# A change to a kernel

A Trainium2 kernel in raw Bass. Each change is traced through the code before it is run; then its result is given, and at the end why.

## The inputs

From the reference program:

~~~python
kernel_name = 'mk_conv_attn_hybrid_d2_conv_nhwc1024_r4_ac42e3'
~~~

The reference program's inputs, by name, type and shape:

~~~text
x: float32 [16, 16, 16, 256]
L0_conv_t: float32 [16]
L0_conv_weights1: float32 [16, 16, 16, 2]
L0_conv_ke_weights: float32 [4, 8, 32]
L0_conv_ke_bias: float32 [1, 1, 32]
L1_attn_W_q: float32 [256, 256]
L1_attn_W_k: float32 [256, 256]
L1_attn_W_v: float32 [256, 256]
L1_attn_W_o: float32 [256, 256]
L1_ffn_router_w: float32 [256, 8]
L1_ffn_w_fc: float32 [8, 256, 1024]
L1_ffn_w_proj: float32 [8, 1024, 256]
~~~

## The kernel

This version passes the check below. Parts that the changes do not touch are left out, as marked.

~~~python
from contextlib import ExitStack
import numpy as np
import concourse.bass as bass
from concourse import mybir
F32 = mybir.dt.float32
BF16 = mybir.dt.bfloat16
F32R = mybir.dt.float32r
I32 = mybir.dt.int32
ALU = mybir.AluOpType
ACT = mybir.ActivationFunctionType
AX_X = mybir.AxisListType.X
P = 128
B, HT, WI, D = 16, 16, 16, 256
TOK = B * HT * WI
SEQ = HT * WI
NT = TOK // P
DH = D // P
MODES = 16
MC = 2 * MODES
NG = WI * MC // P
HEADS, MIDCH = 4, 32
CHUNKS = 4
CB = B // CHUNKS
CT = CB * DH
GN_EPS, LN_EPS = 1e-5, 1e-5
E, DFF = 8, 1024
FC = DFF // P
PICKS = 2
PAIRS = B // 2
EARLY_PAIRS = PAIRS - 2
PT = NT // PAIRS
WHERE = 64
GS = 256
GROUPS = (TOK * PICKS - E) // GS + E
ROW_W, ROW_ID = D, D + E
ROW = D + E + 1
REGION = TOK + GS
LATE = 3
LATE_BEHIND = 3, 5, 7
assert LATE_BEHIND[-1] < TOK // GS
IDLE_ROW = E * REGION
MASKED = -2.0 ** 100
MAGIC = 1.5 * 2.0 ** 23
TWO_PI = 2.0 * np.pi
PI_LOW = 3.1415925
def two_pi_parts():
    parts, rest = [], TWO_PI
    for _ in range(3):
        step = 2.0 ** (np.floor(np.log2(rest)) - 8)
        parts.append(float(np.floor(rest / step) * step))
        rest -= parts[-1]
    return parts + [float(np.float32(rest))]
TIME_PARTS = (P, P, 3, HT)
CONV_PARTS = (NG * WI * 2, NG * WI * 2, 3 * MC, DH * MC, P, 2)
ATTN_PARTS = (P, P, 2 * P, 2 * PT * E, DH * E)
def split(a, parts):
    ends = np.cumsum(parts)
    return [a[:, int(end - n):int(end)] for end, n in zip(ends, parts)]
def constants():
    l = np.arange(D)
    x = np.arange(MODES)
    angle = 2 * np.pi * np.outer(l, x) / D
    dft = np.stack([np.cos(angle), -np.sin(angle)], axis=-1).reshape(D, MC)
    weight = np.where(x == 0, 1.0, 2.0)[:, None] / D
    idft = np.stack([np.cos(angle.T) * weight, -np.sin(angle.T) * weight], axis=1).reshape(MC, D)
    same_mode = np.repeat(np.repeat(np.eye(MODES), 2, 0), 2, 1)
    c, c2 = np.arange(MC)[:, None] % 2, np.arange(MC)[None, :] % 2
    sign_r = np.where((c == 1) & (c2 == 0), -1.0, 1.0)
    sign_i = np.where((c == 0) & (c2 == 1), 1.0, -1.0)
    masks = np.stack([same_mode * sign_r, same_mode * sign_i, same_mode * (c == 0)], axis=1)
    masks = np.tile(masks, (4, 1, 1))
# ... lines 72 to 76 left out
    angles = np.stack([np.tile(freqs, 2), np.repeat([1.0, 0.0], half), np.repeat([0.0, 1.0], half)], axis=1)
# ... lines 78 to 81 left out
    experts = np.stack([np.tile(E - np.arange(E), (P, PT, 1)), np.tile(REGION * np.arange(E), (P, PT, 1))], axis=1)
    counting = np.stack([np.triu(np.ones((P, P)), 1), np.ones((P, P))], axis=1)
    numbers = np.broadcast_to(np.arange(GROUPS)[None, :, None], (P, GROUPS, E))
    return {
        "dft": dft.astype(f), "masks": masks.astype(f), "group": np.kron(np.eye(P // 8), np.full((8, 8), 1 / 8)).astype(f),
        "angles": angles.astype(f), "causal": causal.astype(f), "counting": counting.astype(f), "experts": experts.astype(f),
        "ident": np.eye(P, dtype=f), "idft": idft.astype(f), "fill": fill, "ids": ids, "numbers": numbers.astype(f),
    }
def hybrid_block(nc, x_tok_d, x_ch_d, time_in_d, conv_in_d, w_in_d, attn_in_d, w_ffn_d, c_ident_d, c_idft_d, c_fill_d,
                 c_ids_d, c_numbers_d, out_d, slots_d):
    with ExitStack() as ctx:
        start = -(-nc.sbuf_base // 32) * 32
        ctx.enter_context(nc.sbuf_tensor("arena", [P, nc.sbuf_usable_end - start - 64], mybir.dt.uint8))
        filled = {}
        def place(area, name, shape, dt=F32):
            at = filled.setdefault(area, AREAS[area][0])
            size = -(-int(np.prod(shape[1:])) * 4 // 32) * 32
            assert at + size <= AREAS[area][1], (area, name)
            filled[area] = at + size
            return nc.alloc_sbuf_tensor_at(name, shape, dt, offset=start + at)
        EXPERT = (DH * DFF + FC * D) * 4
        SENT_BYTES = 6912
        end = (nc.sbuf_usable_end - start - 64) // 32 * 32
        weights_at = end - E * EXPERT
        AREAS = {
# ... lines 107 to 113 left out
        def at(name, shape, dt=F32):
            return place("attention", name, shape, dt)
        def cv(name, shape, dt=F32):
            return place("conv", name, shape, dt)
        def ff(name, shape, dt=F32):
            return place("ffn", name, shape, dt)
        def ps(name):
            return ctx.enter_context(nc.psum_tensor(name, [P, 512], F32))
        def sem(name):
            return ctx.enter_context(nc.semaphore(name))
# ... lines 124 to 134 left out
        mixr_w, mixi_w, masks, dft, group, bias = split(conv_in[:, :], CONV_PARTS)
        mixr_w, mixi_w = (a.rearrange("p (g o c) -> p g o c", g=NG, o=WI) for a in (mixr_w, mixi_w))
        masks = masks.rearrange("p (n m) -> p n m", n=3)
        dft = dft.rearrange("p (h m) -> p h m", h=DH)
        idft = cv("idft", [MC, D])
        w_in = cv("w_in", [P, 4, DH, D])
        wq, wk, wv, wo_t = (w_in[:, n] for n in range(4))
        mix_r = cv("mix_r", [P, NG, WI, MODES, 2])
        mix_i = cv("mix_i", [P, NG, WI, MODES, 2])
        mix_abs = cv("mix_abs", [P, WI, MODES, 2])
        sq = cv("sq", [P, NG * WI, 2])
        wsq = cv("wsq", [P, NG * WI])
        wabs = cv("wabs", [P, NG * WI])
        wabs_sum = cv("wabs_sum", [P, WI])
        ang = cv("ang", [MIDCH, 4, HT])
# ... lines 150 to 153 left out
        tabs = cv("tabs", [P, HT])
        inv = cv("inv", [P, NG * HT])
        gst = cv("gst", [P, CHUNKS, CT, 6])
        gmv = cv("gmv", [P, CHUNKS, CT, 2])
# ... lines 158 to 162 left out
        gnb = cv("gnb", [P, CHUNKS, CT])
        zr = at("zr", [P, NG, B, HT])
        zi = at("zi", [P, NG, B, HT])
        x = at("x", [P, NT, D])
        power = at("power", [P, 4])
# ... lines 168 to 173 left out
        ident_16 = at("ident_16", [P, P], BF16)
        spec_parts = at("spec_parts", [3 * MC, SEQ], F32R)
        idft_parts = at("idft_parts", [3 * MC, D], F32R)
        ids = place("sent", "ids", [P, NT], I32)
        fill = place("sent", "fill", [P, 2, ROW])
        spec = at("spec", [MC, TOK])
        qk_w = at("qk_w", [P, DH, D])
        vo_w = at("vo_w", [P, DH, D])
# ... lines 182 to 209 left out
        before = at("before", [P, PT, E])
# ... lines 211 to 231 left out
        psT1, psT2, psG, psV, psS, psP, psO, psI = banks = [ps(n) for n in (
            "psT1", "psT2", "psG", "psV", "psS", "psP", "psO", "psI")]
        ld_emb, ld_qkvo, ld_conv, ld_attn, ld_ident, ld_idft = (
            sem(n) for n in ("ld_emb", "ld_qkvo", "ld_conv", "ld_attn", "ld_ident", "ld_idft"))
        ld_x = [sem("ld_x_first"), sem("ld_x_rest")]
        ld_xc = [sem(f"ld_xc{c}") for c in range(CHUNKS)]
        emb_step, emb_ready, sin_ready, temb_mm, temb_step, temb_ready = (
            sem(n) for n in ("emb_step", "emb_ready", "sin_ready", "temb_mm", "temb_step", "temb_ready"))
        mix_built, wabs_step, wabs_ready, norm_mm, inv_step, inv_ready = (
            sem(n) for n in ("mix_built", "wabs_step", "wabs_ready", "norm_mm", "inv_step", "inv_ready"))
        qkvo_mm, qkvo_ready = sem("qkvo_mm"), sem("qkvo_ready")
        gn_step, gn_stats, gn_mm, gn_var, gn_sd, gn_rs, gn_done, gn_done_dve = (
            sem(n) for n in ("gn_step", "gn_stats", "gn_mm", "gn_var", "gn_sd", "gn_rs", "gn_done", "gn_done_dve"))
        dft_mm, z_ready, mix_mm, spec_ready = (sem(n) for n in ("dft_mm", "z_ready", "mix_mm", "spec_ready"))
        idft_step, idft_ready = sem("idft_step"), sem("idft_ready")
        spec_upper, spec_upper_act, idft_mm, x1_ready, xn_ready = (
            sem(n) for n in ("spec_upper", "spec_upper_act", "idft_mm", "x1_ready", "xn_ready"))
# ... lines 249 to 267 left out
        wabs_summed, exp_loaded = sem("wabs_summed"), sem("exp_loaded")
# ... lines 269 to 277 left out
        def gn_tile(c, n):
            at = (c * CB + n // DH) * SEQ
            return xc[:, n % DH, at:at + SEQ]
        def on(b):
            return not isinstance(b, int) or 0 <= b < B
        def later(b):
            return not isinstance(b, int) or b > 0
        def weights_in(eng, e):
            if e:
                eng.wait_ge(ld_w, 16 * e)
            eng.dma_start(w_ffn[:, (e + LATE) % E, :], w_ffn_d[e]).then_inc(ld_w, 16)
        def slots_there(eng):
            for half in range(2):
                eng.wait_ge(scattered[half], SENT * PAIRS)
            eng.wait_ge(filled_up, 16 * E)
        def load_group(eng, g):
            at_row = eng.value_load(table[0:1, 1, bass.ds(g, 1)], min_val=0, max_val=IDLE_ROW)
            eng.dma_start(xg[:, :, :], slots_d[bass.ds(at_row, GS)].rearrange("(s p) r -> p s r", p=P)).then_inc(xg_loaded, 16)
        def after_attention(eng):
            eng.wait_ge(x2_stored, 16 * (B + 1))
            eng.wait_ge(row_filled, B)
            eng.wait_ge(counts_mm, 1)
            eng.wait_ge(plan_ready, 2)
            eng.wait_ge(late_ready, 1)
        SENT = 16 * 2 * PICKS
        NORM_TILES = slice(0, 2), slice(2, 4)
        def slots_of(j):
            return slot_last if isinstance(j, int) and j == PAIRS - 1 else slot
        def g_on(g):
            return not isinstance(g, int) or 0 <= g < GROUPS
        def run_groups(eng, body):
            body(0, 0)
            pairs = (GROUPS - 2) // 2
            with eng.Fori(0, pairs) as i:
                body(i * 2 + 1, 1)
                body(i * 2 + 2, 0)
            for g in range(1 + 2 * pairs, GROUPS):
                body(g, g % 2)
        def on_pair(j):
            return not isinstance(j, int) or 0 <= j < PAIRS
        def run_attention(eng, body):
            for k in range(-1, 5):
                body(k, k % 2, (k - 4) // 2)
            with eng.Fori(0, (B - 8) // 2) as i:
                body(i * 2 + 5, 1, i)
                body(i * 2 + 6, 0, i + 1)
            for k in range(B - 3, B + 5):
                body(k, k % 2, (k - 4) // 2)
        block = ctx.enter_context(nc.Block())
        @block.sync
        def _(sp):
# ... lines 329 to 336 left out
            sp.dma_start(ident[:, :], c_ident_d).then_inc(ld_ident, 16)
            sp.dma_start(idft[:, :], c_idft_d).then_inc(ld_idft, 16)
            for n, at in enumerate((slice(0, NT // 4), slice(NT // 4, NT))):
                sp.dma_start(x[:, at, :], x_tok_d.rearrange("(n p) d -> p n d", p=P)[:, at, :]).then_inc(ld_x[n], 16)
# ... lines 341 to 345 left out
            sp.dma_start(out_d[TOK:TOK + GS].rearrange("(s p) d -> p s d", p=P), fill[:, :, 0:D]).then_inc(x2_stored, 16)
            sp.wait_ge(mix_mm, NG)
            sp.wait_ge(qkvo_mm, 2)
            sp.wait_ge(exp_loaded, 1)
# ... lines 350 to 358 left out
                at_row = sp.value_load(tail[0:1, e:e + 1], min_val=e * REGION, max_val=e * REGION + TOK)
                sp.dma_start(slots_d[bass.ds(at_row, GS)].rearrange("(s p) r -> p s r", p=P),
                             fill[:, :, :]).then_inc(filled_up, 16)
            after_attention(sp)
            slots_there(sp)
            sp.wait_ge(idle_stored, 16)
            sp.wait_ge(meta_read, 2)
            sp.wait_ge(xg_t_mm, 1)
            load_group(sp, 1)
            sp.wait_ge(late_ready, 1)
            for n in range(LATE):
                if n < LATE - 1:
                    behind = sp.value_load(late_need[0:1, n:n + 1], min_val=16, max_val=16 * LATE_BEHIND[n])
                    sp.wait_ge(xg_loaded, behind)
                    sp.sem_inc(sp_passed, 1)
                else:
                    sp.wait_ge(xg_loaded, 16 * LATE_BEHIND[n])
                weights_in(sp, E - LATE + n)
            sp.wait_ge(y_added, 32 * GROUPS)
        @block.gpsimd
        def _(pool):
            nc.gpsimd.memset(power[:, :], -0.5).then_inc(power_ready, 1)
            pool.wait_ge(power_ready, 1)
            pool.sem_inc(slots_complete, 1)
            pool.wait_ge(ld_conv, 16)
            for src, dst, m in ((mixr_w, mix_r, 0), (mixi_w, mix_i, 1)):
                for g in range(NG):
                    nc.gpsimd.tensor_tensor(
                        dst[:, g], src[:, g].unsqueeze(2).broadcast_to([P, WI, MODES, 2]),
                        masks[:, m].rearrange("p (a x c) -> p a x c", a=1, c=2).broadcast_to([P, WI, MODES, 2]),
                        ALU.mult).then_inc(mix_built, 1)
            pool.wait_ge(wabs_summed, 1)
            nc.gpsimd.tensor_tensor(
                mix_abs[:, :], wabs_sum[:, :].rearrange("p (o x c) -> p o x c", x=1, c=1).broadcast_to([P, WI, MODES, 2]),
                masks[:, 2].rearrange("p (a x c) -> p a x c", a=1, c=2).broadcast_to([P, WI, MODES, 2]),
                ALU.mult).then_inc(mix_built, 1)
            def gate():
                pool.sem_inc(pool_passed, 1)
            def rsqrt(b, norm):
                t = NORM_TILES[norm]
                pool.wait_ge(var_ready[norm], b + 1)
                nc.gpsimd.tensor_tensor(rs[:, t], rs[:, t], power[:, t], ALU.pow).then_inc(rs_ready[norm], 1)
            def split_spec(b):
                this = spec[:, bass.ds(b * SEQ, SEQ)]
                pool.wait_ge(idft_mm, b)
                gate()
                nc.gpsimd.tensor_copy(spec_parts[0:MC, :], this).then_inc(spec_upper, 1)
                pool.wait_ge(spec_upper, b + 1)
                gate()
                nc.gpsimd.tensor_tensor(spec_parts[2 * MC:, :], this, spec_parts[0:MC, :].bitcast(F32),
                                        ALU.subtract).then_inc(spec_lower, 1)
                pool.wait_ge(spec_lower, b + 1)
                gate()
            def scatter(b, half, j):
                pool.wait_ge(row_filled, b + 1)
                pool.wait_ge(weights_ready, j + 1)
                gate()
                tiles = slice(2 * half, 2 * half + 2)
                to = slots_of(j)
                nc.gpsimd.tensor_copy(row[half][:, :, ROW_W:ROW_W + E], weights[:, tiles, :]).then_inc(row_ready, 1)
                nc.gpsimd.tensor_copy(row[half][:, :, ROW_ID].bitcast(I32), ids[:, bass.ds(b * 2, 2)]).then_inc(row_ready, 1)
                pool.wait_ge(row_ready, b * 2 + 2)
                pool.wait_ge(slot_ready, j + 1)
                gate()
                for s in range(2):
                    t = 2 * half + s
                    for n in range(PICKS):
                        nc.gpsimd.indirect_dma_start(
                            slots_d, bass.IndirectOffsetOnAxis(ap=to[:, n, t:t + 1], axis=0), row[half][:, s, :],
                            None).then_inc(scattered[half], 16)
            def pool_slot(k, odd, j):
                if on(k + 1):
                    rsqrt(k + 1, 0)
                if on(k + 2):
                    split_spec(k + 2)
                if on(k - 1):
                    rsqrt(k - 1, 1)
                if on(k - 5):
                    scatter(k - 5, 0 if odd else 1, j if odd else j - 1)
            pool.wait_ge(ld_route, 16 * 2)
            run_attention(pool, pool_slot)
            def add(g):
                if later(g):
                    pool.wait_ge(y_added, g * 32)
                pool.wait_ge(meta_read, g * 2 + 2)
                gate()
                nc.gpsimd.tensor_copy(add_id[:, :], slot_id[:, bass.ds(g, 1), :]).then_inc(id_ready, 1)
                pool.wait_ge(y_ready, g * 2 + 2)
                pool.wait_ge(id_ready, g + 1)
                gate()
                for s in range(2):
                    nc.gpsimd.indirect_dma_start(
                        out_d, bass.IndirectOffsetOnAxis(ap=add_id[:, s:s + 1], axis=0), y[:, s, :], None,
                        compute_op=ALU.add).then_inc(y_added, 16)
            def proj_lower(g):
                e = pool.value_load(table[0:1, 0, bass.ds(g, 1)], min_val=0, max_val=E - 1)
                for a in range(2):
                    pool.wait_ge(pj_hi_ready, g * 2 + a + 1)
                    nc.gpsimd.tensor_tensor(
                        pj_lo[:, 4 * a:4 * a + 4, :],
                        w_ffn[:, bass.ds(e, 1), (2 + a) * DFF:(3 + a) * DFF].rearrange("p a (c d) -> p (a c) d", d=D),
                        pj_hi[:, 4 * a:4 * a + 4, :].bitcast(F32), ALU.subtract).then_inc(pj_lo_ready, 1)
            after_attention(pool)
            slots_there(pool)
            pool.sem_inc(slots_complete, 1)
            proj_lower(0)
            proj_lower(1)
            add(0)
            with pool.Fori(2, GROUPS) as g:
                proj_lower(g)
                add(g - 1)
            add(GROUPS - 1)
        @block.scalar
        def _(act):
# ... lines 473 to 491 left out
            def copy(out, src, done, **kw):
                nc.scalar.activation(out, src, ACT.Copy, **kw).then_inc(done, 1)
            def normed_in(b):
                act.wait_ge(t1_mm, b + 1)
                if later(b):
                    act.wait_ge(s_mm, b)
                copy(xn_t[:, :, :], psT1[:, :], xnt_ready)
            def keys_in(b):
                act.wait_ge(g_mm, b + 1)
                copy(g_t[:, :, :], psG[:, :], gt_ready, scale=float(D) ** -0.5)
            def router_in(b):
                act.wait_ge(t2_mm, b + 1)
                if later(b):
                    act.wait_ge(r_mm, b)
                copy(xn2_t[:, :, :], psT2[:, :], xn2t_ready)
            def keep(b):
                act.wait_ge(xn2_ready, b * 2 + 2)
                copy(xn2_kept[:, bass.ds(b * 2, 2), :], xn2[:, :, :], kept)
            def probs_out(b):
                act.wait_ge(pt_mm, b + 1)
                if later(b):
                    act.wait_ge(pv_mm, b)
                copy(p_t[:, :], psP[:, 0:3 * P], pt_ready)
            def values(b):
                act.wait_ge(v_mm, b + 1)
                if later(b):
                    act.wait_ge(pv_mm, b)
                copy(v_b[:, :, :], psV[:, :], v_ready)
            def pick_ratio(j):
                act.wait_ge(gap_ready, j + 1)
                if later(j):
                    act.wait_ge(weights_ready, j)
                nc.scalar.activation(ratio[:, :], gap[:, :], ACT.Exp).then_inc(ratio_ready, 1)
            def fill_row(b, half, j):
                act.wait_ge(kept, b + 1)
                if later(j):
                    act.wait_ge(scattered[half], j * SENT)
                copy(row[half][:, :, 0:D], xn2_kept[:, bass.ds(b * 2, 2), :], row_filled)
            def softmax(b):
                act.wait_ge(nmax_ready, b + 1)
                if later(b):
                    act.wait_ge(pt_mm, b)
                    act.wait_ge(rinv_ready, b)
                nc.scalar.activation(p_b[:, 0:P], psS[:, 0:P], ACT.Exp, bias=nmax[:, 0:1],
                                     accum_out=rsum[:, 0:1]).then_inc(probs_ready, 1)
                nc.scalar.activation(p_b[:, P:3 * P], psS[:, P:3 * P], ACT.Exp, bias=nmax[:, 1:2],
                                     accum_out=rsum[:, 1:2]).then_inc(probs_ready, 1)
            def upper_spec(b):
                act.wait_ge(idft_mm, b)
                copy(spec_parts[MC:2 * MC, :], spec[:, bass.ds(b * SEQ, SEQ)], spec_upper_act)
            def act_slot(k, odd, j):
                if on(k):
                    normed_in(k)
                if on(k - 1):
                    softmax(k - 1)
                if on(k - 2):
                    router_in(k - 2)
                if on(k - 1):
                    probs_out(k - 1)
                if on(k):
                    keys_in(k)
                if on(k - 2):
                    keep(k - 2)
                if on(k + 2):
                    upper_spec(k + 2)
                if odd and on_pair(j):
                    pick_ratio(j)
                if on(k):
                    values(k)
                if on(k - 5):
                    fill_row(k - 5, 0 if odd else 1, j if odd else j - 1)
            run_attention(act, act_slot)
            def expert_of(g):
                return act.value_load(table[0:1, 0, bass.ds(g, 1)], min_val=0, max_val=E - 1)
            def fc_upper(g, par):
                e = expert_of(g)
                landed = act.value_load(table[0:1, 2, bass.ds(g, 1)], min_val=16, max_val=16 * E)
                if not isinstance(g, int) or g > 1:
                    act.wait_ge(up_mm, g * 4 - 4)
                act.wait_ge(ld_w, landed)
                for a in range(DH):
                    copy(fc_hi[par][:, a, :], w_ffn[:, bass.ds(e, 1), a * DFF:(a + 1) * DFF].rearrange("p a f -> p (a f)"),
                         fc_hi_ready)
            def proj_upper(g, a):
                e = expert_of(g)
                if later(g):
                    act.wait_ge(down_mm, g * 2 + a - 1)
                copy(pj_hi[:, 4 * a:4 * a + 4, :],
                     w_ffn[:, bass.ds(e, 1), (2 + a) * DFF:(3 + a) * DFF].rearrange("p a (c d) -> p (a c) d", d=D),
                     pj_hi_ready)
            def x_upper(g):
                act.wait_ge(xg_t_mm, g + 1)
                if later(g):
                    act.wait_ge(up_mm, g * 4)
                copy(x_hi[:, :, :], psS[:, :], x_hi_ready)
            def gelu(g, c):
                act.wait_ge(up_mm, g * 4 + c + 1)
                if c >= 2 or later(g):
                    act.wait_ge(h_ready, g * 4 + c - 1)
                nc.scalar.activation(h[:, c % 2, :, :], banks[c][:, :], ACT.Gelu).then_inc(gelu_done, 1)
            def outputs(g):
                act.wait_ge(down_mm, g * 2 + 2)
                if later(g):
                    act.wait_ge(y_added, g * 32)
                for s, bank in enumerate((psP, psO)):
                    nc.scalar.activation(y[:, s, :], bank[:, 0:D], ACT.Copy,
                                         scale=slot_w[:, bass.ds(g, 1), s]).then_inc(y_ready, 1)
# ... lines 599 to 632 left out
        def _(dve):
            steps = [0]
            def link(ins):
                steps[0] += 1
                ins.then_inc(emb_step, 1)
                dve.wait_ge(emb_step, steps[0])
            v = nc.vector
            def alone(s, value):
                dve.wait_ge(s, value)
                dve.sem_inc(dve_passed, 1)
# ... lines 643 to 645 left out
            link(v.tensor_scalar(turns, a, 1 / TWO_PI, MAGIC, ALU.mult, ALU.add))
            link(v.tensor_scalar(turns, turns, MAGIC, None, ALU.subtract))
            for turn in two_pi_parts():
                link(v.scalar_tensor_tensor(a, turns, -turn, a, ALU.mult, ALU.add))
# ... lines 650 to 658 left out
            def time_weights():
                dve.wait_ge(temb_mm, 1)
                for c in range(2):
                    v.tensor_scalar(temb[:, c, :], psT1[:, c * HT:(c + 1) * HT], bias[:, c:c + 1], None,
                                    ALU.add).then_inc(temb_step, 1)
                dve.wait_ge(temb_step, 2)
                v.tensor_tensor(tsq[:, :, :], temb[:, :, :], temb[:, :, :], ALU.mult).then_inc(temb_step, 1)
                dve.wait_ge(temb_step, 3)
                v.tensor_tensor(tpow[:, :], tsq[:, 0, :], tsq[:, 1, :], ALU.add).then_inc(temb_step, 1)
            gn_steps = [0]
            def gn_link(ins):
                gn_steps[0] += 1
                ins.then_inc(gn_step, 1)
                dve.wait_ge(gn_step, gn_steps[0])
            def gn_statistics(c):
                dve.wait_ge(ld_xc[c], 16)
                for n in range(CT):
                    ins = v.bn_stats(gst[:, c, n, :], gn_tile(c, n))
                gn_link(ins)
            def gn_moments(c):
                for n in range(CT):
                    ins = v.bn_aggr(gmv[:, c, n, :], gst[:, c, n, :])
                gn_link(ins)
                mean, var = gmv[:, c, :, 0], gmv[:, c, :, 1]
                gn_link(v.tensor_tensor(gsq[:, c, :], mean, mean, ALU.mult))
                v.tensor_tensor(var, var, gsq[:, c, :], ALU.add).then_inc(gn_stats, 1)
            def gn_variance(c):
                dve.wait_ge(gn_mm, c + 1)
                gn_link(v.tensor_copy(ggm[:, c, :, :], psO[:, 0:2 * CT]))
                gn_link(v.tensor_tensor(gsq[:, c, :], ggm[:, c, :, 0], ggm[:, c, :, 0], ALU.mult))
                gn_link(v.tensor_tensor(gvar[:, c, :], ggm[:, c, :, 1], gsq[:, c, :], ALU.subtract))
                v.tensor_scalar(gvar[:, c, :], gvar[:, c, :], GN_EPS, None, ALU.add).then_inc(gn_var, 1)
            def gn_scale(c):
                dve.wait_ge(gn_sd, c + 1)
                gn_link(v.reciprocal(grs[:, c, :], gsd[:, c, :]))
                v.scalar_tensor_tensor(gnb[:, c, :], ggm[:, c, :, 0], -1.0, grs[:, c, :], ALU.mult, ALU.mult).then_inc(gn_rs, 1)
            gn_statistics(0)
            gn_moments(0)
            dve.wait_ge(wabs_ready, 1)
            v.tensor_reduce(wabs_sum[:, :], wabs[:, :].rearrange("p (g o) -> p o g", g=NG), AX_X, ALU.add).then_inc(wabs_summed, 1)
            time_weights()
            for c in range(1, CHUNKS):
                gn_statistics(c)
                gn_variance(c - 1)
                gn_moments(c)
                gn_scale(c - 1)
            gn_variance(CHUNKS - 1)
            dve.wait_ge(norm_mm, 1)
            v.tensor_scalar(inv[:, :], psI[:, 0:NG * HT], 1e-12, 1.0, ALU.add, ALU.max).then_inc(inv_step, 1)
            dve.wait_ge(inv_step, 1)
            v.reciprocal(inv[:, :], inv[:, :]).then_inc(inv_ready, 1)
            gn_scale(CHUNKS - 1)
            dve.wait_ge(gn_rs, CHUNKS)
            for n in range(CT // 2, CT):
                tile = gn_tile(CHUNKS - 1, n)
                v.tensor_scalar(tile, tile, ggm[:, CHUNKS - 1, n, 0:1], grs[:, CHUNKS - 1, n:n + 1], ALU.subtract,
                                ALU.mult).then_inc(gn_done_dve, 1)
            dve.wait_ge(ld_attn, 16)
            v.tensor_copy(causal_16[:, :], causal).then_inc(mask_ready, 1)
            v.tensor_copy(ident_16[:, :], ident_in).then_inc(mask_ready, 1)
            dve.wait_ge(ld_idft, 16)
            v.tensor_copy(idft_parts[0:MC, :], idft[:, :]).then_inc(idft_step, 1)
            v.tensor_copy(idft_parts[2 * MC:, :], idft[:, :]).then_inc(idft_ready, 1)
            dve.wait_ge(idft_step, 1)
            v.tensor_tensor(idft_parts[MC:2 * MC, :], idft[:, :], idft_parts[0:MC, :].bitcast(F32),
                            ALU.subtract).then_inc(idft_ready, 1)
            for g in range(NG):
                dve.wait_ge(dft_mm, g + 1)
                for z, c in ((zr, 0), (zi, 1)):
                    v.tensor_tensor(z[:, g, :, :], banks[g][:, 0:B * HT],
                                    temb[:, c:c + 1, :].broadcast_to([P, B, HT]), ALU.mult).then_inc(z_ready, 1)
            dve.wait_ge(inv_ready, 1)
            for o in range(WI):
                og, j = o // 4, o % 4
                if j == 0:
                    dve.wait_ge(mix_mm, og + 1)
                rows = slice(32 * j, 32 * j + 32)
                v.tensor_tensor(spec[:, :].rearrange("p (b t o) -> p b t o", b=B, o=WI)[:, :, :, o],
                                banks[4 + og][rows, 0:B * HT],
                                inv[rows, og * HT:(og + 1) * HT].unsqueeze(1).broadcast_to([32, B, HT]),
                                ALU.mult).then_inc(spec_ready, 1)
            def tiles_of(b):
                return x[:, bass.ds(b * 2, 2), :]
            def conv_out(b):
                dve.wait_ge(idft_mm, b + 1)
                v.tensor_tensor(tiles_of(b), psI[:, :], tiles_of(b), ALU.add).then_inc(x1_ready, 1)
            def sums_inverse(b):
                dve.wait_ge(probs_ready, b * 2 + 2)
                v.reciprocal(rinv[:, :], rsum[:, :]).then_inc(rinv_ready, 1)
            def attn_out(b):
                dve.wait_ge(pv_mm, b + 1)
                dve.wait_ge(rinv_ready, b + 1)
                rows = tiles_of(b)
                for s in range(2):
                    v.scalar_tensor_tensor(rows[:, s, :], psO[:, s * D:(s + 1) * D], rinv[:, s:s + 1], rows[:, s, :],
                                           ALU.mult, ALU.add).then_inc(x2_ready, 1)
            def variances(b, norm):
                t = NORM_TILES[norm]
                alone(stats_ready[norm], b + 1)
                for n in range(t.start, t.stop):
                    ins = v.bn_aggr(mv[:, n, :], st[:, n, :])
                ins.then_inc(mv_ready[norm], 1)
                dve.wait_ge(mv_ready[norm], b + 1)
                v.tensor_scalar(rs[:, t], mv[:, t, 1], LN_EPS, None, ALU.add).then_inc(var_ready[norm], 1)
            def normed(b, first, out, ready):
                rows = tiles_of(b)
                for s in range(2):
                    n = first + s
                    v.tensor_scalar(out[:, s, :], rows[:, s, :], mv[:, n, 0:1], rs[:, n:n + 1],
                                    ALU.subtract, ALU.mult).then_inc(ready, 1)
            def highest(b):
                dve.wait_ge(s_mm, b + 1)
                if later(b):
                    dve.wait_ge(probs_ready, b * 2)
                v.tensor_reduce(nmax[:, 0:1], psS[:, 0:P], AX_X, ALU.max, negate=True)
                v.tensor_reduce(nmax[:, 1:2], psS[:, P:3 * P], AX_X, ALU.max, negate=True).then_inc(nmax_ready, 1)
            def wide(a):
                return a.unsqueeze(2).broadcast_to([P, PT, E])
            def logits_in(b, half, where_too):
                dve.wait_ge(r_mm, b + 1)
                if where_too is not None:
                    dve.wait_ge(where_mm, where_too + 1)
                v.tensor_copy(logits[:, 2 * half:2 * half + 2, :], psT2[:, 0:2 * E]).then_inc(logits_ready, 1)
            def pick(j):
                STEPS = 11
                count = [0]
                def then(ins):
                    count[0] += 1
                    ins.then_inc(top_step, 1)
                    dve.wait_ge(top_step, j * STEPS + count[0])
# ... lines 789 to 799 left out
                if later(j):
                    dve.wait_ge(ratio_ready, j)
                v.tensor_tensor(gap[:, :], best[:, 1, :], best[:, 0, :], ALU.subtract).then_inc(gap_ready, 1)
                assert count[0] == STEPS
            def count_picks(j):
                if later(j):
                    dve.wait_ge(where_mm, j)
                    v.tensor_tensor(before[:, 0], before[:, PT - 1], picked[:, PT - 1], ALU.add).then_inc(before_ready, 1)
                else:
                    v.memset(before[:, 0], 0.0).then_inc(before_ready, 1)
                dve.wait_ge(before_ready, j * (PT + 1) + 1)
                v.tensor_tensor(picked[:, :, :], hot[:, 0], hot[:, 1], ALU.add).then_inc(before_ready, 1)
                for t in range(1, PT):
                    dve.wait_ge(before_ready, j * (PT + 1) + t + 1)
                    v.tensor_tensor(before[:, t], before[:, t - 1], picked[:, t - 1], ALU.add).then_inc(before_ready, 1)
            def weigh(j):
                STEPS = 5
                count = [0]
                def then(ins):
                    count[0] += 1
                    ins.then_inc(pick_step, 1)
                    dve.wait_ge(pick_step, j * STEPS + count[0])
# ... lines 822 to 833 left out
            def find_slots(j):
# ... lines 835 to 841 left out
                dve.wait_ge(slot_step, j * 3 + 3)
                if later(j) and slots_of(j) is slot:
                    for half in range(2):
                        dve.wait_ge(scattered[half], j * SENT)
                    dve.sem_inc(dve_passed, 1)
                v.tensor_copy(slots_of(j)[:, :, :], slot_f[:, :, :]).then_inc(slot_ready, 1)
            def need_of_first():
                v.tensor_scalar(need[:, :], where[:, 0, 0:1], float(GS), -1.0,
                                ALU.is_ge, ALU.mult).then_inc(need_step, 1)
                dve.wait_ge(need_step, 1)
                v.tensor_scalar(need[:, :], need[:, :], 2.0, None, ALU.add).then_inc(need_step, 1)
                dve.wait_ge(need_step, 2)
                v.tensor_copy(first_need[:, :], need[:, :]).then_inc(need_step, 1)
            def dve_slot(k, odd, j):
                if isinstance(k, int) and (k + 1) * 2 == NT // 4:
                    dve.wait_ge(ld_x[1], 16)
                if on(k + 1):
# ... lines 859 to 861 left out
                if on(k + 1):
# ... lines 863 to 867 left out
                    variances(k + 1, 0)
                if on_pair(j):
                    if odd:
                        weigh(j)
                    else:
# ... lines 873 to 886 left out
                if on(k - 2):
                    logits_in(k - 2, odd, j if odd and on_pair(j) else None)
                if on_pair(j):
                    if odd:
                        find_slots(j)
                        if isinstance(j, int) and j == EARLY_PAIRS:
                            need_of_first()
                    else:
# ... lines 895 to 903 left out
            dve.wait_ge(spec_ready, WI)
            v.tensor_copy(spec_parts[0:MC, :], spec[:, 0:SEQ]).then_inc(spec_upper, 1)
            v.tensor_copy(spec_parts[MC:2 * MC, :], spec[:, 0:SEQ]).then_inc(spec_upper_act, 1)
            dve.wait_ge(spec_upper, 1)
            v.tensor_tensor(spec_parts[2 * MC:, :], spec[:, 0:SEQ], spec_parts[0:MC, :].bitcast(F32),
                            ALU.subtract).then_inc(spec_lower, 1)
            dve.wait_ge(ld_x[0], 16)
            run_attention(dve, dve_slot)
            plan_steps = [0]
            def step(ins):
                plan_steps[0] += 1
                ins.then_inc(plan_step, 1)
                dve.wait_ge(plan_step, plan_steps[0])
# ... lines 917 to 925 left out
            step(v.tensor_scalar(n_groups, n_groups, MAGIC, None, ALU.add))
            step(v.tensor_scalar(n_groups, n_groups, MAGIC, None, ALU.subtract))
            step(v.tensor_tensor_scan(ends, ones, n_groups, 0.0, ALU.mult, ALU.add))
            dve.wait_ge(ld_numbers, 16)
# ... lines 930 to 933 left out
            step(v.tensor_reduce(plan[:, 1, :], past_end[:, :, :], AX_X, ALU.max))
            step(v.tensor_tensor(plan[:, 1, :], numbers[:, :, 0], plan[:, 1, :], ALU.subtract))
            step(v.tensor_scalar(plan[:, 2, :], plan[:, 0, :], float(E), float(GS), ALU.is_lt, ALU.mult))
            step(v.tensor_tensor(plan[:, 1, :], plan[:, 1, :], plan[:, 2, :], ALU.mult))
# ... lines 938 to 951 left out
            def expert_of(g):
                return dve.value_load(table[0:1, 0, bass.ds(g, 1)], min_val=0, max_val=E - 1)
            def lower(out, whole, upper, done):
                v.tensor_tensor(out, whole, upper.bitcast(F32), ALU.subtract).then_inc(done, 1)
            def fc_lower(g, par):
                e = expert_of(g)
                for a in range(DH):
                    dve.wait_ge(fc_hi_ready, g * 2 + a + 1)
                    lower(fc_lo[par][:, a, :], w_ffn[:, bass.ds(e, 1), a * DFF:(a + 1) * DFF].rearrange("p a f -> p (a f)"),
                          fc_hi[par][:, a, :], fc_lo_ready)
            def x_lower(g):
                dve.wait_ge(x_hi_ready, g + 1)
                lower(x_lo[:, :, :], psS[:, :].rearrange("p (h n) -> p h n", h=DH), x_hi[:, :, :], x_lo_ready)
            def hidden(g, c):
                dve.wait_ge(gelu_done, g * 4 + c + 1)
                v.tensor_copy(h_hi[:, 2 * c:2 * c + 2, :], h[:, c % 2]).then_inc(h_hi_ready, 1)
                dve.wait_ge(h_hi_ready, g * 4 + c + 1)
                lower(h_lo[:, 2 * c:2 * c + 2, :], h[:, c % 2], h_hi[:, 2 * c:2 * c + 2, :], h_ready)
            def slot_meta(g):
                at = dve.value_load(table[0:1, 3, bass.ds(g, 1)], min_val=0, max_val=E - 1) + ROW_W
                alone(xg_loaded, g * 16 + 16)
                v.tensor_copy(slot_w[:, bass.ds(g, 1), :].rearrange("p a s -> p s a"), xg[:, :, bass.ds(at, 1)]).then_inc(meta_read, 1)
                v.tensor_copy(slot_id[:, bass.ds(g, 1), :].rearrange("p a s -> p s a"),
                              xg[:, :, ROW_ID:ROW_ID + 1].bitcast(I32)).then_inc(meta_read, 1)
            def dve_group(g, par):
                if g_on(g + 1):
                    fc_lower(g + 1, 1 - par)
                hidden(g, 0)
                hidden(g, 1)
                if g_on(g + 1):
                    slot_meta(g + 1)
                hidden(g, 2)
                hidden(g, 3)
                if g_on(g + 1):
                    x_lower(g + 1)
# ... lines 987 to 993 left out
        def _(pe):
# ... lines 995 to 1000 left out
            def group_means(c):
                pe.wait_ge(gn_stats, c + 1)
                if c:
                    pe.wait_ge(gn_var, c)
                mm(psO[:, 0:2 * CT], group[:, :], gmv[:, c, :, :], start=True, stop=True).then_inc(gn_mm, 1)
            def fold(w, m, bank):
                for a in range(DH):
                    for e in range(DH):
                        ins = mm(bank[:, a * D:(a + 1) * D], w[:, e, a * P:(a + 1) * P], m[:, e, :],
                                 start=(e == 0), stop=(e == DH - 1))
                ins.then_inc(qkvo_mm, 1)
            def spectra(half):
                cols = slice(half * SEQ // 2, (half + 1) * SEQ // 2)
                for g in range(NG):
                    for j in range(4):
                        for hh in range(DH):
                            ins = mm(banks[g][32 * j:32 * j + 32, cols], dft[:, hh, :],
                                     xc[:, hh, :].rearrange("p (n i) -> p i n", i=WI)[:, 4 * g + j, cols],
                                     start=(hh == 0), stop=(hh == DH - 1))
                    if half:
                        ins.then_inc(dft_mm, 1)
            for c in range(CHUNKS - 1):
                group_means(c)
            pe.wait_ge(mix_built, 2 * NG + 1)
            pe.wait_ge(temb_ready, 1)
            for og in range(NG):
                ins = mm(psI[:, og * HT:(og + 1) * HT],
                         mix_abs[:, og * 4:(og + 1) * 4].rearrange("p o x c -> p (o x c)"), tabs[:, :],
# ... lines 1029 to 1038 left out
            pe.wait_ge(inv_step, 1)
            for og in range(NG):
                for g in range(NG):
                    for n, (w, z) in enumerate(((mix_r, zr), (mix_i, zi))):
                        if og == 0:
                            pe.wait_ge(z_ready, 2 * g + n + 1)
                        ins = mm(banks[4 + og][:, 0:B * HT],
                                 w[:, g, og * 4:(og + 1) * 4].rearrange("p o x c -> p (o x c)"),
                                 z[:, g].rearrange("p b t -> p (b t)"), start=(g == 0 and n == 0),
                                 stop=(g == NG - 1 and n == 1))
                ins.then_inc(mix_mm, 1)
            pe.wait_ge(ld_attn, 16)
            pe.wait_ge(ld_ident, 16)
            pe.wait_ge(idft_ready, 2)
            def idft_of(b):
                pe.wait_ge(spec_upper_act, b + 1)
                pe.wait_ge(spec_lower, b + 1)
                if later(b):
                    pe.wait_ge(x1_ready, b)
                for s in range(2):
                    ins = mm(psI[:, s * D:(s + 1) * D], spec_parts[:, s * P:(s + 1) * P], idft_parts[:, :], start=True, stop=True)
                ins.then_inc(idft_mm, 1)
            def transposes(b, rows, bank, ready, done, bank_read, pairs_read=None):
                pe.wait_ge(ready, b * 2 + 2)
                if later(b):
                    pe.wait_ge(bank_read, b)
                if pairs_read is not None:
                    pe.wait_ge(where_read, pairs_read)
                for hh in range(DH):
                    for s in range(2):
                        ins = nc.tensor.transpose(bank[:, hh * SEQ + s * P:hh * SEQ + (s + 1) * P],
                                                  rows[:, s, hh * P:(hh + 1) * P], ident[:, :])
                ins.then_inc(done, 1)
            def query_keys(b):
                pe.wait_ge(xnt_ready, b + 1)
                if later(b):
                    pe.wait_ge(gt_ready, b)
                for a in range(DH):
                    for hh in range(DH):
                        ins = mm(psG[:, a * SEQ:(a + 1) * SEQ], qk_w[:, hh, a * P:(a + 1) * P], xn_t[:, hh, :],
                                 start=(hh == 0), stop=(hh == DH - 1))
                ins.then_inc(g_mm, 1)
            def values(b):
                pe.wait_ge(xnt_ready, b + 1)
                if later(b):
                    pe.wait_ge(v_ready, b)
                for s in range(2):
                    for hh in range(DH):
                        ins = mm(psV[:, s * D:(s + 1) * D], xn_t[:, hh, s * P:(s + 1) * P], vo_w[:, hh, :],
                                 start=(hh == 0), stop=(hh == DH - 1))
                ins.then_inc(v_mm, 1)
            def route(b):
                pe.wait_ge(xn2t_ready, b + 1)
                for s in range(2):
                    for hh in range(DH):
                        ins = mm(psT2[:, s * E:(s + 1) * E], xn2_t[:, hh, s * P:(s + 1) * P],
                                 router[:, hh, :], start=(hh == 0), stop=(hh == DH - 1))
                ins.then_inc(r_mm, 1)
            def count_before(j):
                pe.wait_ge(before_ready, (j + 1) * (PT + 1))
                mm(psT2[:, WHERE:WHERE + PT * E], counting[:, 0, :], picked[:, :, :], start=True, stop=False)
                mm(psT2[:, WHERE:WHERE + PT * E], counting[:, 1, :], before[:, :, :], start=False, stop=True).then_inc(where_mm, 1)
            def scores(b):
                pe.wait_ge(gt_ready, b + 1)
                if later(b):
                    pe.wait_ge(probs_ready, b * 2)
                for s in range(2):
                    block = psS[:, s * P:(2 * s + 1) * P]
                    q = [g_t[:, hh, s * P:(s + 1) * P] for hh in range(DH)]
                    keys = [xn_t[:, hh, 0:(s + 1) * P] for hh in range(DH)]
                    mm(block, q[0], keys[0], start=True, stop=False)
                    mm(block[:, s * P:(s + 1) * P], ident_16[:, :], causal_16[:, :], start=False, stop=False)
                    ins = mm(block, q[1], keys[1], start=False, stop=True)
                ins.then_inc(s_mm, 1)
            def probs_t(b):
                pe.wait_ge(probs_ready, b * 2 + 2)
                if later(b):
                    pe.wait_ge(pt_ready, b)
                for n in range(3):
                    ins = nc.tensor.transpose(psP[:, n * P:(n + 1) * P], p_b[:, n * P:(n + 1) * P], ident[:, :])
                ins.then_inc(pt_mm, 1)
            def attend(b):
                pe.wait_ge(pt_ready, b + 1)
                pe.wait_ge(v_ready, b + 1)
                if later(b):
                    pe.wait_ge(x2_ready, b * 2)
                mm(psO[:, 0:D], p_t[:, 0:P], v_b[:, 0, :], start=True, stop=True)
                mm(psO[:, D:2 * D], p_t[:, P:2 * P], v_b[:, 0, :], start=True, stop=False)
                mm(psO[:, D:2 * D], p_t[:, 2 * P:3 * P], v_b[:, 1, :], start=False, stop=True).then_inc(pv_mm, 1)
            def pe_slot(k, odd, j):
                if isinstance(k, int) and k == 0:
                    fold(wv, wo_t, psP)
                    pe.wait_ge(qkvo_ready, 2)
# ... lines 1132 to 1135 left out
                if on(k - 2):
                    transposes(k - 2, xn2, psT2, xn2_ready, t2_mm, logits_ready, None if odd or not on_pair(j - 1) else j)
                if on(k):
                    query_keys(k)
                if on(k - 1):
                    probs_t(k - 1)
                if on(k - 2):
                    route(k - 2)
                if odd and on_pair(j):
                    count_before(j)
                if on(k - 1):
# ... lines 1147 to 1158 left out
            def three(w_hi, w_lo, m_hi, m_lo):
                return (w_hi, m_hi), (w_hi, m_lo), (w_lo, m_hi)
            def x_transposes(g):
                pe.wait_ge(xg_loaded, g * 16 + 16)
                if later(g):
                    pe.wait_ge(x_lo_ready, g)
                for hh in range(DH):
                    for s in range(2):
                        ins = nc.tensor.transpose(psS[:, hh * GS + s * P:hh * GS + (s + 1) * P],
                                                  xg[:, s, hh * P:(hh + 1) * P], ident[:, :])
                ins.then_inc(xg_t_mm, 1)
            def up(g, par):
                pe.wait_ge(x_lo_ready, g + 1)
                pe.wait_ge(fc_lo_ready, g * 2 + 2)
                for f in range(FC):
                    c = f // 2
                    if f % 2 == 0 and later(g):
                        pe.wait_ge(gelu_done, g * 4 + c - 3)
                    n = 0
# ... lines 1178 to 1198 left out
            def pe_group(g, par):
                up(g, par)
                if g_on(g + 1):
                    x_transposes(g + 1)
                down(g)
# ... lines 1204 to 1212 left out
    def rows(a):
        return np.ascontiguousarray(a.transpose(0, 2, 3, 1, 4).reshape(NG, P, WI, 2).transpose(1, 0, 2, 3))
# ... lines 1215 to 1237 left out
def kernel(**inputs):
# ... lines 1239 to 1242 left out
    for name, a in laid_out(inputs).items():
        a = np.ascontiguousarray(a)
        arrays["in_" + name] = a
        args.append(nc.dram_tensor("in_" + name, a.shape, mybir.dt.from_np(a.dtype), kind="ExternalInput").ap())
    args.append(nc.dram_tensor("out", (TOK + GS, D), F32, kind="ExternalOutput").ap())
    args.append(nc.dram_tensor("slots", (IDLE_ROW + GS, ROW), F32, kind="Internal").ap())
# ... lines 1249 to 1252 left out
~~~

## The check

Each version is built for the chip and then run in the instruction-level simulator with its race detector on. The run must end, and the outputs must be finite and agree with the reference within bounds. A version can fail by a data race, a semaphore race, a deadlock, NaN or inf, wrong values, a read of memory that it has not written, or a refusal by the build. The simulator fills memory that was never written with NaN and refuses most reads of bytes that still belong to an earlier tile.

## Change 1, to the kernel above

~~~diff
--- before.py
+++ after.py
@@ -392,6 +392,15 @@
                 mix_abs[:, :], wabs_sum[:, :].rearrange("p (o x c) -> p o x c", x=1, c=1).broadcast_to([P, WI, MODES, 2]),
                 masks[:, 2].rearrange("p (a x c) -> p a x c", a=1, c=2).broadcast_to([P, WI, MODES, 2]),
                 ALU.mult).then_inc(mix_built, 1)
+            pool.wait_ge(ld_idft, 16)
+            nc.gpsimd.tensor_copy(idft_parts[0:MC, :], idft[:, :]).then_inc(idft_step, 1)
+            pool.wait_ge(idft_step, 1)
+            pool.wait_ge(mix_built, 2 * NG + 1)
+            nc.gpsimd.tensor_copy(idft_parts[2 * MC:, :], idft[:, :]).then_inc(idft_ready, 1)
+            pool.wait_ge(idft_ready, 1)
+            nc.gpsimd.tensor_tensor(idft_parts[MC:2 * MC, :], idft[:, :], idft_parts[0:MC, :].bitcast(F32),
+                                    ALU.subtract).then_inc(idft_ready, 1)
+            pool.wait_ge(idft_ready, 2)
             def gate():
                 pool.sem_inc(pool_passed, 1)
             def rsqrt(b, norm):
@@ -540,6 +549,8 @@
                 act.wait_ge(idft_mm, b)
                 copy(spec_parts[MC:2 * MC, :], spec[:, bass.ds(b * SEQ, SEQ)], spec_upper_act)
             def act_slot(k, odd, j):
+                if odd and on_pair(j):
+                    pick_ratio(j)
                 if on(k):
                     normed_in(k)
                 if on(k - 1):
@@ -554,8 +565,6 @@
                     keep(k - 2)
                 if on(k + 2):
                     upper_spec(k + 2)
-                if odd and on_pair(j):
-                    pick_ratio(j)
                 if on(k):
                     values(k)
                 if on(k - 5):
@@ -716,12 +725,6 @@
             dve.wait_ge(ld_attn, 16)
             v.tensor_copy(causal_16[:, :], causal).then_inc(mask_ready, 1)
             v.tensor_copy(ident_16[:, :], ident_in).then_inc(mask_ready, 1)
-            dve.wait_ge(ld_idft, 16)
-            v.tensor_copy(idft_parts[0:MC, :], idft[:, :]).then_inc(idft_step, 1)
-            v.tensor_copy(idft_parts[2 * MC:, :], idft[:, :]).then_inc(idft_ready, 1)
-            dve.wait_ge(idft_step, 1)
-            v.tensor_tensor(idft_parts[MC:2 * MC, :], idft[:, :], idft_parts[0:MC, :].bitcast(F32),
-                            ALU.subtract).then_inc(idft_ready, 1)
             for g in range(NG):
                 dve.wait_ge(dft_mm, g + 1)
                 for z, c in ((zr, 0), (zi, 1)):
~~~

### Trace

1. Hunks in diff order.
   - Pool gains a block after the `mix_abs` product: it waits on `ld_idft`, copies `idft` to `idft_parts[0:MC]` (`idft_step`) and to `idft_parts[2 * MC:]` (`idft_ready`), then subtracts into `idft_parts[MC:2 * MC]` (`idft_ready`). It also waits on `mix_built` 9.
   - ACT's `pick_ratio(j)` moves to the top of `act_slot` (`gap`, `ratio`, `gap_ready`, `ratio_ready`, `weights_ready`).
   - The old place between `upper_spec` and `values` is emptied.
   - DVE loses its three idft instructions and the waits `ld_idft` 16 and `idft_step` 1.

2. Operands of the new Pool block. MC = 32 and D = 256. `idft` is `[32, 256]` F32 in SBUF at partitions 0-31. The outputs are partitions 0-31, 64-95 and 32-63 of the 96-partition `idft_parts`. No PSUM is touched, which is what Pool needs. The `F32R` output and the `.bitcast(F32)` input have the same form as the retained `split_spec`, where Pool writes `spec_parts[0:MC, :]` and subtracts into another partition range. Every shape is 32 by 256, and the three writes cover all 96 partitions that `mm(..., spec_parts[...], idft_parts[:, :])` contracts. The order high, low, high is unchanged: `idft - high` goes to the middle. This closes legality and values.

3. Does the subtraction read bytes that another Q7 core may still be writing? The Trainium skill's GPSIMD reference says consecutive Pool instructions are no barrier between cores and asks for a wait on the producer's completion. The input `idft_parts[0:MC]` is written by the first copy, which raises `idft_step` to 1, and `pool.wait_ge(idft_step, 1)` precedes the subtraction. `idft` itself comes from the DMA with `then_inc(ld_idft, 16)`, and Pool waits for the full 16. Both inputs are complete.

4. Semaphore counts. `mix_built` receives 4 from mix_r, 4 from mix_i and 1 from `mix_abs`, so 2 * NG + 1 = 9 is exactly reached. `idft_step` receives one increment. `idft_ready` goes to 1 from the high copy; Pool waits for 1 before issuing the subtraction, so only that increment can meet that wait. The subtraction brings 2, met by `pool.wait_ge(idft_ready, 2)` and by PE's `pe.wait_ge(idft_ready, 2)`. DVE's increments are gone, so 2 stays the total. The two increments are ordered more tightly than before.

5. Can Pool block for ever here? Its needs are `ld_idft`, issued by SP in the load sequence, and its own completions. `wabs_summed` was already required one instruction earlier. DVE's `wabs_summed` increment comes before the `dft_mm` loop and does not depend on idft. PE waits for `idft_ready` only after the mix matmuls, and no new Pool line waits for PE. SP's lines before the ident load are left out; the printed ones after it, up to the idft DMA, hold no wait. No cycle appears.

6. The removed DVE block also ordered the read of `idft` before later overwrites of the conv area. Formerly DVE read it ahead of the `z_ready` increments, so `mix_mm` came after that read. Now Pool reads it, and PE can reach `mix_mm` 4 through `z_ready`, `inv_step` and `mix_built` while Pool is still in this block. Can SP load expert weights over `idft` too early?
   The printed gate on SP is `sp.wait_ge(mix_mm, NG)`, then `sp.wait_ge(qkvo_mm, 2)`, then `exp_loaded`. `mix_mm` alone no longer covers the read, so the second wait decides.

7. `qkvo_mm` is incremented once per `fold`. One call is printed: `fold(wv, wo_t, psP)` in `pe_slot` at k == 0, followed by `pe.wait_ge(qkvo_ready, 2)`. The other fold is in unseen lines. With two folded matrices, `qk_w` and `vo_w`, the value 2 requires the printed one. PE reaches `pe_slot` only after `pe.wait_ge(ld_ident, 16)` and `pe.wait_ge(idft_ready, 2)`, which stand straight after the mix loop. Pool's second `idft_ready` increment comes on completion of the subtraction, and the high copy completed earlier by the wait for 1; the first copy by `idft_step`. So `qkvo_mm` 2 implies that all three reads of `idft` are over. The line `sp.wait_ge(qkvo_mm, 2)` closes the overwrite question.

8. Pool now writes `idft_parts` earlier than DVE did, before group normalisation ends. Could those bytes still hold something live? `idft_parts` is taken by the bump allocator from "attention", the same area as `zr`, `zi` and `x`, so no neighbour in that area shares them. The area bounds are left out. `x` is loaded by SP into this area without a printed wait on normalisation, and `zr` is written while `mix_r` in "conv" is live. Nothing printed shows an earlier tenant; the later ffn tenants arrive after attention, as `after_attention` demands.

9. Does DVE need the removed waits elsewhere? Its following instructions read `banks[g]`, `temb`, `inv` and `spec`. None reads `idft` or `idft_parts`. The first `spec_parts` split uses `spec_upper`, a different semaphore. No consumer was left behind.

10. The ACT move. `run_attention` gives j = (k - 4) // 2, so even k = 2j + 4 and odd k = 2j + 5 share j. At k = 5, j = 0 the call now waits for `gap_ready` 1 before `normed_in(5)`. `gap_ready` comes from `pick(j)` on DVE. The calls inside `dve_slot` are partly left out, but `weigh` stands in the odd branch, and `logits_in(0)` and `logits_in(1)` happen at k = 2 and 3, so pick belongs in the even branch, k = 4.
    Does DVE at k = 4 need anything ACT does at k = 5? `conv_out(5)` needs `spec_upper_act` 6, that is `upper_spec(5)`, issued by ACT at k = 3. `highest(4)` needs scores(4), hence `gt_ready` 5 from `keys_in(4)` at k = 4. Attention output for 3 needs `probs_out(3)`, ACT k = 4. `logits_in(2)` needs `router_in(2)`, ACT k = 4. None reaches into slot 5.

11. Middle and last trips. For i = 1 the odd body has k = 7, j = 1: `gap_ready` 2 from DVE k = 6, `weights_ready` 1 from weigh(0) at DVE k = 5. weigh(0) needs `ratio_ready` 1, given by ACT k = 5. At the end k = 19, j = 7: `gap_ready` 8 from k = 18 and `weights_ready` 7 from k = 17. At k = 1 and 3, j is -2 and -1, so `on_pair` is false. The chain moves forward without a cycle; the price is an ACT stall.

12. Buffers around the move. `ratio` is protected by `weights_ready` j, and `gap` by DVE's `dve.wait_ge(ratio_ready, j)`. The other ACT increments keep their order among themselves. Could DVE have relied on `ratio_ready` to know that ACT's `keep(k-2)` or `upper_spec` had finished? That increment exists only in odd slots, while these reads happen in both parities and carry their own `kept` and `spec_upper_act`; the waits on `kept` are in unseen lines. No printed access rests on `ratio_ready` for them.

13. Weighing. The riskiest new access is Pool's read of `idft` against the expert weights, closed by `sp.wait_ge(qkvo_mm, 2)` through PE's `idft_ready` 2. The moved Exp slows ACT but asks only for the preceding DVE slot. The residual risk lies in unseen area bounds and slot bodies. The forecast is a pass.

Verdict before the run: it passes the check (chance of passing: 86 in 100).

### Result

The version passed the check.

## Why change 1 passed

A near version failed with a data race:

~~~text
RaceCondition: Serialization hazard (Pool instruction with Q7 core 4 writing SBUF partitions 64-79 then Pool instruction with Q7 core 0 writing SBUF partitions 64-79): the earlier instruction is Pool instruction #15 and engine Pool is only synchronized with Pool instructions through #5 when the current instruction issues; two Q7 cores both reading, or both writing, the same 16 SBUF partitions at the same time can corrupt data and hang the Pool engine (seen on trn2 hardware). Make the Pool engine wait for the earlier instruction's completion before it issues the current one.
Earlier instruction:
[cut]
~~~

From that version to this one:

~~~diff
--- before.py
+++ after.py
@@ -395,6 +395,7 @@
             pool.wait_ge(ld_idft, 16)
             nc.gpsimd.tensor_copy(idft_parts[0:MC, :], idft[:, :]).then_inc(idft_step, 1)
+            pool.wait_ge(idft_step, 1)
+            pool.wait_ge(mix_built, 2 * NG + 1)
             nc.gpsimd.tensor_copy(idft_parts[2 * MC:, :], idft[:, :]).then_inc(idft_ready, 1)
-            pool.wait_ge(idft_step, 1)
             pool.wait_ge(idft_ready, 1)
             nc.gpsimd.tensor_tensor(idft_parts[MC:2 * MC, :], idft[:, :], idft_parts[0:MC, :].bitcast(F32),
~~~

The riskiest place is the copy into `idft_parts[2 * MC:, :]`. Its output starts at partition 64, so by the settled counting from an operand's start partition, Q7 core 0 writes partitions 64-79. The mix products just before it write outputs that start at partition 0 over 128 partitions, so there core 4 writes 64-79. The buffers differ, yet the 16 SBUF partitions are the same.

The message states the deciding rule: two cores must not write the same 16 partitions at the same time. The Trainium skill's GPSIMD page adds that consecutive Pool instructions are no barrier between cores.

A line that closes this pair is `pool.wait_ge(mix_built, 2 * NG + 1)`: 4 + 4 + 1 = 9 increments, so every product has completed before that copy issues. The near version lacks it there and fails with core 4 then core 0 on 64-79, synchronized only through #5. The earlier instruction, #15, is likely the `mix_abs` product; the message's text is cut before naming it. The diff also moves `pool.wait_ge(idft_step, 1)` ahead of the copy. That wait names only the first copy, whose output is partitions 0-31, but the message counts synchronization through an instruction number and the first copy comes after the products, so it may close this pair too; each line alone is not run.

In the kernel before the change DVE wrote `idft_parts`, so no second Pool core was involved. Afterwards `pool.wait_ge(idft_ready, 2)` holds later Pool work back.

On a chip. No chip run of this version is shown, and a pass in the simulator leaves that open.

The trace in hindsight. The forecast was right. Steps 6 and 7 closed the expert-weight overwrite through `qkvo_mm`, and steps 10 and 11 the ACT move. The trace did miss the risk that the near run exposes: step 3 treated the missing barrier between cores only as stale reads, and step 4 counted `mix_built` to 9 without saying which writes that wait separates. Step 2 noted the start partitions but never mapped them to cores. Step 8 rested on left-out area bounds; step 10 on unseen `pick` and `dve_slot` lines, step 7 on an unseen second fold, and step 12 on unseen `kept` waits. The pass settles, for the simulator's run, the doubts over a cycle and over the early write of `idft_parts`.

To carry over. When work with partition-offset outputs moves to Pool, map each operand's start partition to Q7 cores and check that a completion wait separates it from earlier Pool instructions in which another core writes the same 16 partitions, even in a different buffer.
